# A change to a kernel

A Trainium2 kernel in raw Bass for eight cores. Each change is traced through the code before it is run; then its result is given, and at the end why.

## The inputs

From the reference program:

~~~python
kernel_name = 'mk_sandwich_d1_jaxref_r8_0d72cb'
_drawn_inputs = setup_inputs
def setup_inputs(seed: int=0):
    np.random.seed(seed)
    _w = jnp.asarray
    def _L0_attn_setup():
        import jax, jax.numpy as jnp
        import numpy as np
        HEADS = 16
        DIM_HEAD = 64
        key = jax.random.key(seed)
        ks = jax.random.split(key, 5)
        b, n, dim = (4, 256, 128)
        return {'x': jax.random.normal(ks[0], (b, n, dim), dtype=jnp.float32), 'Wq': jax.random.normal(ks[1], (dim, HEADS * DIM_HEAD), dtype=jnp.float32) * dim ** (-0.5), 'Wkv': jax.random.normal(ks[2], (dim, DIM_HEAD), dtype=jnp.float32) * dim ** (-0.5), 'null_kv': jax.random.normal(ks[3], (DIM_HEAD,), dtype=jnp.float32), 'Wout': jax.random.normal(ks[4], (HEADS * DIM_HEAD, dim), dtype=jnp.float32) * (HEADS * DIM_HEAD) ** (-0.5)}
    _L0_attn_in = _L0_attn_setup()
    def _L0_ffn_setup():
        import jax, jax.numpy as jnp
        import numpy as np
        DIM = 128
        HIDDEN = 512
        E = 8
        K = 2
        def _ffn_hidden(h, multiple_of=32):
            h = int(2 * h / 3)
            return multiple_of * ((h + multiple_of - 1) // multiple_of)
        EXP_HID = _ffn_hidden(HIDDEN)
        SH_HID = _ffn_hidden(HIDDEN // 2)
        def _swiglu(t, a, b, c):
            return jax.nn.silu(t @ a) * (t @ c) @ b
        key = jax.random.key(seed)
        ks = jax.random.split(key, 8)
        def xavier(k, shape, fan_in, fan_out):
            lim = np.sqrt(6.0 / (fan_in + fan_out)).astype(np.float32)
            return jax.random.uniform(k, shape, jnp.float32, -lim, lim)
        return {'x': jax.random.normal(ks[0], (2, 256, DIM), jnp.float32), 'gate_w': xavier(ks[1], (E, DIM), DIM, E), 'w1': xavier(ks[2], (E, DIM, EXP_HID), DIM, EXP_HID), 'w2': xavier(ks[3], (E, EXP_HID, DIM), EXP_HID, DIM), 'w3': xavier(ks[4], (E, DIM, EXP_HID), DIM, EXP_HID), 'sw1': xavier(ks[5], (DIM, SH_HID), DIM, SH_HID), 'sw2': xavier(ks[6], (SH_HID, DIM), SH_HID, DIM), 'sw3': xavier(ks[7], (DIM, SH_HID), DIM, SH_HID)}
    _L0_ffn_in = _L0_ffn_setup()
    _d = {'L0_attn_x': _L0_attn_in['x'], 'L0_attn_Wq': _L0_attn_in['Wq'], 'L0_attn_Wkv': _L0_attn_in['Wkv'], 'L0_attn_null_kv': _L0_attn_in['null_kv'], 'L0_attn_Wout': _L0_attn_in['Wout'], 'L0_ffn_gate_w': _L0_ffn_in['gate_w'], 'L0_ffn_w1': _L0_ffn_in['w1'], 'L0_ffn_w2': _L0_ffn_in['w2'], 'L0_ffn_w3': _L0_ffn_in['w3'], 'L0_ffn_sw1': _L0_ffn_in['sw1'], 'L0_ffn_sw2': _L0_ffn_in['sw2'], 'L0_ffn_sw3': _L0_ffn_in['sw3']}
    _x0 = _d['L0_attn_x']
    _d['L0_attn_x'] = jax.random.normal(jax.random.fold_in(jax.random.key(seed), 1), (2, 1024, 128), dtype=_x0.dtype)
    del _x0
    return _d
def setup_inputs(seed=0):
    import zlib
    import numpy as np
    out = dict(_drawn_inputs(seed))
    spreads = {}
    factors = {}
    for name, (base, spread) in spreads.items():
        noise = np.random.default_rng([zlib.crc32(name.encode()), seed]).standard_normal(out[name].shape)
        drawn = base * np.exp(spread * noise) if base else spread * noise
        out[name] = jnp.asarray(drawn.astype(out[name].dtype))
    for name, factor in factors.items():
        out[name] = (out[name] * factor).astype(out[name].dtype)
    return out
~~~

## The kernel

This version passes the check below. Parts that the changes do not touch are left out, as marked.

~~~python
from contextlib import ExitStack
import numpy as np
import concourse.bass as bass
from concourse import mybir
F32 = mybir.dt.float32
F32R = mybir.dt.float32r
BF16 = mybir.dt.bfloat16
ALU = mybir.AluOpType
ACT = mybir.ActivationFunctionType
AX_X = mybir.AxisListType.X
CORES = 8
P = 128
CH = 512
EPS = 1e-5
MASKED = -1.0e38
LOWEST = -3.0e38
def pieces_of_hidden(experts, hid, shared_hid):
    shared = [(c, min(P, shared_hid - c), None) for c in range(0, shared_hid, P)]
    pieces = shared[:1]
    owners = []
    for c in range(0, experts * hid, P):
        owner = (c // hid, (c + P - 1) // hid)
        if owner[0] != owner[1] or owner not in owners:
            owners.append(owner)
        pieces.append((shared_hid + c, P, len(owners) - 1))
    return pieces + shared[1:]
def wide_parts(p, dh, experts, tiles, heads, group):
    def spans(sizes):
        ends = np.cumsum(sizes)
        return [(int(e) - n, int(e)) for e, n in zip(ends, sizes)]
    return spans([p, 2 * dh, experts, 1, tiles]), spans([p, heads * group, p + 2, heads * tiles])
def gate_patterns(experts, hid):
    patterns = []
    for c in range(0, experts * hid, P):
        owner = (c + np.arange(P)) // hid
        if owner[0] != owner[-1] or not patterns or patterns[-1][-1] != owner[0] or patterns[-1][0] != owner[0]:
            patterns.append(owner)
    return patterns
def sandwich_layer(nc, x_own, x_keys, wq, wide_f, wide_b, wout, w_up, sw2, w2, select, out):
    TOK, D = x_own.shape
    N = x_keys.shape[0]
    DH = 64
    HEADS = wq.shape[1] // DH
    QH = 4
    QUADS = HEADS // QH
    PAIRS = HEADS // 2
    KB = N // P
    STRIDE = N // TOK
    TB = TOK // P
    GQ = P // QH
    E = select.shape[0] - DH
    UNITS_UP = w_up.shape[2]
    SHID = sw2.shape[0]
    HID = w2.shape[0] // E
    K_SCALE = float(DH) ** -0.5
    assert D == P and DH == 64 and N == 2 * CH and TB == 2 and GQ * KB == TOK and KB == 8
    PIECES = pieces_of_hidden(E, HID, SHID)
    NPC = len(PIECES)
    SHARED = [i for i, (_, _, gate) in enumerate(PIECES) if gate is None]
    gated = {i: n for n, i in enumerate(i for i in range(NPC) if i not in SHARED)}
    GATES = select.shape[1]
    COLS = QH * TOK
    HALF = COLS // 2
    ORDER = [[0], [1, 7], [2, 6], [3, 5], [4]]
    BLOCKED = [[(0, 0), (1, 0), (3, 0)], [(2, 0)], [(0, 1), (1, 1)], [(2, 1), (3, 1)], [(4, 1), (6, 1)],
# ... lines 66 to 75 left out
    S, NPB, QB = len(steps), 3, 3
    start.append(S)
    LQ = start[QUADS - 1]
    WEIGH_AT = [(0,), (), (1, 2), (), (3, 4)]
    BLOCK_STEPS = 2
    def total(parts):
        return sum(QH * (t1 - t0) for _, t0, t1 in parts)
    def others(s):
        return [part for part in steps[s][1] if part[0]]
    def first_tile_of(s):
        q, end = steps[s][0], steps[s][1][0][2]
        return next(i for i in range(start[q], start[q + 1]) if steps[i][1][0][0] == 0 and steps[i][1][0][2] == end)
    def edge_groups(s):
        q = steps[s][0]
        if s == start[q + 1] - 1:
            return (KB // 2, KB) if q == QUADS - 1 else (0, KB)
        return (0, KB // 2) if s == LQ + BLOCK_STEPS - 1 else None
# ... lines 93 to 102 left out
    units = []
    for g in range(KB):
        seen = P * (g + 1) + 2
# ... lines 106 to 111 left out
    U = len(units)
    SLOTS = 1 + max(u[3] for u in units)
    MB = 3
    FIRST_FILL = {1: ["max"] * 3, 2: ["max"] * 5, 3: ["max"] * 5 + ["q"], 4: ["max"] * 1, 5: ["mt"]}
    WARM = (24, 3, 3, 8)
    FILL = {0: ["max"] * 4, 1: ["max"] * 4 + ["q"], 2: ["max"] * 5, 3: ["max", "den", "mt"], 4: []}
# ... lines 118 to 135 left out
    HALF_UNITS, TURN_AT = sum(u[0] < KB // 2 for u in units), 7
# ... lines 137 to 141 left out
    uses += [("o", QUADS - 1, 1), ("den", QUADS - 1, 0), ("proj", QUADS - 1, 0)]
    use_no = {u: n for n, u in enumerate(uses)}
    KEYS_AT_A_TIME = ((0, KB // 4), (KB // 4, KB // 2), (KB // 2, KB))
    NORM_ENGINE = ["dve", "dve", "act", "dve"] * 2
    NORM_NO = [NORM_ENGINE[:t + 1].count(engine) for t, engine in enumerate(NORM_ENGINE)]
    NCHUNK = 8
    CW = UNITS_UP // NCHUNK
    assert CW * NCHUNK == UNITS_UP
    with ExitStack() as ctx:
        def sb(name, shape, dt=F32):
            return ctx.enter_context(nc.sbuf_tensor(name, shape, dt))
        def sem(name):
            return ctx.enter_context(nc.semaphore(name))
# ... lines 155 to 160 left out
        std, rstd, shift = sb("std", [P, KB]), sb("rstd", [P, KB]), sb("shift", [P, KB])
        wide_sb, wideb_sb = sb("wide_sb", [P, wide_f.shape[1]]), sb("wideb_sb", [P, wide_b.shape[1]], BF16)
        parts_f, parts_b = wide_parts(P, DH, E, KB, QH, GQ)
        ident, wkv_raw, gate_raw, null_col, delta_sb = (wide_sb[:, a:b] for a, b in parts_f)
        identb, maskt, maskn, maske = (wideb_sb[:, a:b] for a, b in parts_b)
        key_scale = sb("key_scale", [P, DH])
        eps_sb, scratch = sb("eps_sb", [P, 1]), sb("scratch", [1, 8])
        wkv_hi, wkv_lo = sb("wkv_hi", [P, 2 * DH], F32R), sb("wkv_lo", [P, 2 * DH], F32R)
        kf = sb("kf", [DH, N + 2])
        keys_both = sb("keys_both", [P, 2, N + 2], F32R)
        k_hi, k_lo = keys_both[:, 0, :], keys_both[:, 1, :]
        v_sb, v_edge = sb("v_sb", [P, KB, DH]), sb("v_edge", [KB, DH])
        q_split = sb("q_split", [P, QB, COLS], F32R)
        q_hi = sb("q_hi", [P, 2, COLS], F32R)
        probs = sb("probs", [P, NPB, COLS])
        probs_edge = sb("probs_edge", [KB, 2, KB * QH])
        psums = sb("psums", [P, 2, COLS])
        wq_raw = psums[:].rearrange("p q n -> p (q n)")[:, 0:HEADS * DH]
        m_part, m_all = sb("m_part", [P, KB, SLOTS]), sb("m_all", [P, KB])
        den_t, inv_16, inv = sb("den_t", [P, CH]), sb("inv_16", [P, CH // 32]), sb("inv", [P, CH])
        minus_ident = sb("minus_ident", [P, 3 * DH], F32R)
        o_sb = sb("o_sb", [P, 2, HALF])
        heads_out = sb("heads_out", [P, PAIRS, TOK])
        wout_sb = sb("wout_sb", [P, PAIRS, D])
        gate_hi, gate_lo = sb("gate_hi", [P, E], F32R), sb("gate_lo", [P, E], F32R)
        x_sum, x_mean, x_rest = sb("x_sum", [P, TB, 1]), sb("x_mean", [P, TB, 1]), sb("x_rest", [P, TB, D])
        x1_rest, x1 = sb("x1_rest", [P, TB, D]), sb("x1", [P, TB, D])
        w_sum, take_mean = sb("w_sum", [P, PAIRS, 1]), sb("take_mean", [P, P])
        squares, square_sum = sb("squares", [P, D]), sb("square_sum", [P, 3 * TB])
        logits, rest, comb = sb("logits", [P, TB, E]), sb("rest", [P, TB, E]), sb("comb", [P, TB, E])
        top, low = sb("top", [P, TB, 8]), sb("low", [P, TB])
        comb_t = sb("comb_t", [DH + E, TOK], F32R)
        sel = sb("sel", [DH + E, GATES, P], F32R)
        sel_raw = heads_out[:].rearrange("p a n -> p (a n)")[0:DH + E, 0:GATES * P]
        comb_wide = sb("comb_wide", [P, GATES, TOK])
        NRAW = 4
        wu_raw = sb("wu_raw", [P, NRAW, 2, CW])
# ... lines 198 to 202 left out
        BEHIND = min(NPC - 1, early_pieces.shape[1] - NPC)
        assert BEHIND + keys_pieces.shape[1] >= NPC and all(rows == P for _, rows, _ in PIECES[:-1])
        def down_low_part(i0, i1):
            return early_pieces[:, NPC + i0:NPC + i1, :] if i1 <= BEHIND else keys_pieces[:, i0 - BEHIND:i1 - BEHIND, :]
        NH, NHS = NPB * COLS // TOK, 2 * COLS // TOK
        hidden_hi, hidden_lo = [part[:, 0:2].rearrange("p q (c n) -> p (q c) n", n=TOK) for part in (q_hi, q_split)]
        down_sb = sb("down_sb", [P, TOK])
        silu_sb = xk_sb[:].rearrange("p t d -> p (t d)")[:, 0:3 * TOK].rearrange("p (i n) -> p i n", n=TOK)
        hidden = probs[:].rearrange("p s (c n) -> p (s c) n", n=TOK)
        result = sb("result", [P, TB, D])
        scores = ctx.enter_context(nc.psum_tensor("scores", [P, 2, 2, CH], F32))
        o_ps = ctx.enter_context(nc.psum_tensor("o_ps", [P, CH], F32))
        misc = ctx.enter_context(nc.psum_tensor("misc", [P, MB, CH], F32))
# ... lines 216 to 234 left out
        unit_filled, unit_max, m_ready = sem("unit_filled"), sem("unit_max"), sem("m_ready")
# ... lines 236 to 252 left out
        KV_BANKS, V_BANKS = (scores[:, 1, 1, :], o_ps[:]), (o_ps[:], scores[0:KB, 1, 1, 0:DH])
        O_LAST, DEN_LAST = [misc[:, use_no[kind, QUADS - 1, i] % MB, :] for kind, i in (("o", 1), ("den", 0))]
        O_BANKS = (o_ps[:], O_LAST)
        PROJ_BANKS = (misc[:, use_no["proj", QUADS - 1, 0] % MB, :], scores[:, 0, 0, :])
        TURN_BANKS = [scores[:, 1, t, 0:P] for t in range(TB)]
        LOGIT_BANK, WIDE_BANKS = DEN_LAST, (PROJ_BANKS[0], O_LAST)
        DOWN_BANK = o_ps[:, 0:TOK]
        END_BANKS = (DEN_LAST[:, 0:D], PROJ_BANKS[0][:, 0:D])
        def step_cols(s):
            return scores[:, s % 2, :, :].rearrange("p b n -> p (b n)")
        def query_bank(q):
            return misc[:, use_no["q", q, 0] % MB, :] if q else scores[:, 1, 0, :]
        def queries_of(part, q, odd):
            return part[:, q % QB, :].rearrange("p (g r a n) -> p r a g n", g=KB, r=2, n=GQ)[:, odd]
        def rounded_queries(q):
            return q_split if q else q_hi
        def pairs_of(bank):
            return bank.rearrange("p (a g n) -> p a g n", a=QH // 2, g=KB)
        def parity_of(part, odd):
            return part.rearrange("p (g r n) -> p g r n", r=2, n=GQ * QH // 2)[:, :, odd]
        def own_tokens(part):
            return part.rearrange("p (k n) -> p k n", k=KB)[:, :, 0:GQ]
        def up_bank(i):
            bank = O_LAST
            if i != UP_BANKS:
                n = i - (i > UP_BANKS)
                bank = scores[:, n // 2 % 2, n % 2, :]
            return bank.rearrange("p (m n) -> p m n", m=2)
        def chunk(c):
            return slice(c * CW, (c + 1) * CW)
        HIGH_AT = {1: (0, 1), 3: (2,), 4: (3,), 7: (4,), 9: (5,), 12: (6,), 14: (7,)}
        LOW_ON_POOL = {3: 2, 5: 3, 8: 4, 10: 5}
        LOW_FIRST = 2
        COPY_AT = 2
        UP_BANKS, WIDEN_AT = 4, 6
        FIRST_AT = (9, 10)
        LAG, SEL_AT = 10, 5
        SPLIT_LAG, SPLIT_END, CLOSING = 7, 3, 6
# ... lines 291 to 294 left out
        DOWN_CUT = [(0, BEHIND), (BEHIND, 2 * BEHIND), (2 * BEHIND, NPC - 1), (NPC - 1, NPC)]
        DOWN_AT = {LQ - 4: (0,), LQ - 2: (1,), LQ - 1: (2, 3)}
        QW = QH * DH
        def chunks_for(i):
            c0, rows, _ = PIECES[i]
            return (c0 + rows - 1) // CW + 1
        def tiles_of(engine, tiles=range(KB)):
            return [t for t in tiles if NORM_ENGINE[t] == engine]
        def add_up(eng, s):
            q = steps[s][0]
            eng.wait_ge(probs_ready, s + 1)
            eng.wait_ge(av_done, first_tile_of(s) + 1)
            off, n = 0, sums_after[s] - len(others(s))
            for kb, t0, t1 in others(s):
                w = QH * (t1 - t0)
                eng.wait_ge(summed, n) if n else None
                acc = psums[:, q % 2, QH * t0:QH * t1]
                eng.tensor_tensor(acc, acc, probs[:, step_no[s] % NPB, off:off + w], ALU.add).then_inc(summed, 1)
                off, n = off + w, n + 1
        @block.sync
        def _(sp):
# ... lines 316 to 322 left out
            for c in range(NCHUNK):
# ... lines 324 to 327 left out
                if c == NRAW:
                    for i in SHARED:
                        c0, rows, _ = PIECES[i]
                        sp.dma_start(down_w[0:rows, i, :], sw2[c0:c0 + rows, :]).then_inc(down_loaded, 16)
                    sp.dma_start(down_w[:, min(gated):max(gated) + 1, :], w2.rearrange("(i p) d -> p i d", p=P)
                                 ).then_inc(down_loaded, 16)
# ... lines 334 to 340 left out
        DOWN_LOADS = 16 * (len(SHARED) + 1)
        @block.gpsimd
        def _(pool):
            pool.memset(key_scale[:], K_SCALE)
            pool.memset(eps_sb[:], EPS).then_inc(eps_ready, 1)
            pool.memset(m_all[:], 0.0)
            pool.memset(m_part[:], LOWEST).then_inc(consts_ready, 1)
            pool.memset(q_hi[:].bitcast(F32), 0.0).then_inc(rows_cleared, 1)
            def low(n, low_part, raw, high):
                pool.wait_ge(weights_high, n)
                pool.tensor_tensor(low_part, raw, high.bitcast(F32), ALU.subtract).then_inc(weights_low, 1)
            def low_experts(c):
                pool.wait_ge(up_high, c + 1)
                pool.tensor_tensor(wu_lo[:, :, chunk(c)], wu_raw[:, c % NRAW, :, :],
                                   wu_hi[:, :, chunk(c)].bitcast(F32), ALU.subtract).then_inc(up_low, 1)
# ... lines 356 to 372 left out
            for s in range(LQ):
# ... lines 374 to 376 left out
                if s == start[q + 1] - 1:
                    pool.wait_ge(summed, sums_after[s])
                    pool.wait_ge(edge_ready, q + 1)
                    ends = psums[0:KB, q % 2, GQ - 1::GQ]
                    pool.tensor_tensor(ends, ends, probs_edge[:, q % 2, :], ALU.add).then_inc(sums_ready, 1)
                if s in LOW_ON_POOL:
                    low_experts(LOW_ON_POOL[s])
# ... lines 384 to 397 left out
            pool.wait_ge(mean_ready, 1)
            pool.tensor_tensor(x1[:], x1_rest[:], x_mean[:].broadcast_to([P, TB, D]), ALU.add).then_inc(x1_done, 1)
            for i, (_, rows, gate) in enumerate(PIECES):
                if gate is None:
# ... lines 402 to 407 left out
        def _(act):
            def deviations(n, first, tiles):
                act.wait_ge(var_ready, n)
                act.activation(std[:, first:first + tiles], mv[:, first:first + tiles, 1], ACT.Sqrt, bias=eps_sb[:]
                               ).then_inc(sqrt_done, 1)
            def sum_squares(n, src):
                act.activation(squares[:], src, ACT.Square, accum_out=square_sum[:, n:n + 1]).then_inc(squared, 1)
                act.wait_ge(squared, n + 1)
            def square_roots(n, end):
                act.activation(std[:, n:end], square_sum[:, n:end], ACT.Sqrt, bias=eps_sb[:], scale=1.0 / D
                               ).then_inc(sqrt_done, 1)
            def load_table(n, func):
                act.activation(scratch[:, n:n + 1], eps_sb[0:1, :], func).then_inc(tables_set, 1)
            def high_tokens(n, dst, bank):
                act.wait_ge(turned, n)
                act.activation(dst, bank, ACT.Copy).then_inc(t_high, 1)
            def high_queries(q):
                bank = pairs_of(query_bank(q))
                act.wait_ge(q_filled, q + 1)
                if q == 0:
                    act.wait_ge(rows_cleared, 1)
                for odd in range(2 if q else 1):
                    act.activation(queries_of(rounded_queries(q), q, odd)[0:DH], bank[odd * DH:(odd + 1) * DH], ACT.Copy
                                   ).then_inc(q_high, 1)
            def copy_queries(q):
                act.wait_ge(q_high, 2 * (q + 1))
                act.activation(q_hi[0:DH, q % 2, :], q_split[0:DH, q % QB, :].bitcast(F32), ACT.Copy
                               ).then_inc(q_copied, 1)
            def high_experts(c):
                act.wait_ge(up_loaded[c], 16)
                act.activation(wu_hi[:, :, chunk(c)], wu_raw[:, c % NRAW, :, :], ACT.Copy).then_inc(up_high, 1)
            def high_down(n):
                if n == 0:
                    act.wait_ge(down_loaded, DOWN_LOADS)
                    act.wait_ge(q_filled, QUADS)
                i0, i1 = DOWN_CUT[n]
                rows = PIECES[i0][1]
                act.activation(down_hi[0:rows, i0:i1, :], down_w[0:rows, i0:i1, :], ACT.Copy).then_inc(down_high, 1)
            def take_heads(q, src, dst):
                if q >= 2:
                    act.wait_ge(o_done, q - 1)
                act.activation(dst, src, ACT.Copy).then_inc(o_copied, 1)
            act.wait_ge(eps_ready, 1)
            load_table(0, ACT.Sqrt)
            def normalized(h):
                act.wait_ge(shift_ready, h + 1)
                for t in tiles_of("act", range(h * KB // 2, (h + 1) * KB // 2)):
                    act.activation(xn[:, t, :], xk_sb[:, t, :], ACT.Identity, bias=shift[:, t:t + 1],
                                   scale=rstd[:, t:t + 1]).then_inc(norm_act, 1)
            deviations(1, 0, KB // 2)
            act.wait_ge(wide_loaded, 16)
            act.activation(wkv_hi[:], wkv_raw, ACT.Copy).then_inc(weights_high, 1)
            act.activation(minus_ident[0:DH, DH:2 * DH], ident[0:DH, 0:DH], ACT.Copy, scale=-1.0).then_inc(minus_ready, 1)
            normalized(0)
            deviations(2, KB // 2, KB // 2)
# ... lines 463 to 465 left out
            high_tokens(1, xk_hi[:, 0:CH], scores[:, 0, 0, :])
            act.activation(kf[:, 0:1], null_col[0:DH, :], ACT.Copy, scale=K_SCALE).then_inc(kv_copied, 1)
            act.activation(k_hi[:, 0:1], null_col, ACT.Copy, scale=K_SCALE).then_inc(kv_high, 1)
            high_tokens(2, xk_hi[:, CH:], scores[:, 0, 1, :])
            act.wait_ge(wq_rest_loaded, 16)
            act.activation(wq_hi[:, QW:], wq_raw[:, QW:], ACT.Copy).then_inc(weights_high, 1)
            def high_keys(h):
                act.wait_ge(kv_filled, h + 1)
                act.activation(k_hi[:, 1 + h * CH:1 + (h + 1) * CH], KV_BANKS[h], ACT.Copy, scale=K_SCALE
                               ).then_inc(kv_high, 1)
# ... lines 476 to 531 left out
            act.wait_ge(x_summed, 1)
            act.activation(x_mean[:], x_sum[:], ACT.Copy, scale=1.0 / D).then_inc(mean_ready, 1)
            for t in range(TB):
                act.wait_ge(proj_filled, t + 1)
# ... lines 536 to 546 left out
            def silu(i):
                rows = PIECES[i][1]
                act.wait_ge(up_filled, i + 1)
                if i >= 3:
                    act.wait_ge(hidden_ready, i - 2)
                act.activation(silu_sb[0:rows, i % 3, :], up_bank(i)[0:rows, 0, :], ACT.Silu).then_inc(silu_done, 1)
            def high_hidden(i):
                rows, gate = PIECES[i][1:]
                if gate is None:
                    act.wait_ge(hidden_ready, i + 1)
                else:
                    act.wait_ge(scaled, gated[i] + 1)
                if i >= NHS:
                    act.wait_ge(down_done, i - NHS + 1)
                act.activation(hidden_hi[0:rows, i % NHS, :], hidden[0:rows, i % NH, :], ACT.Copy
                               ).then_inc(hidden_high, 1)
# ... lines 563 to 586 left out
        def _(pe):
            def take(use):
                n = use_no[use]
                if n >= MB:
                    kind, q, i = uses[n - MB]
                    if kind == "q":
                        pe.wait_ge(q_low, 2 * (q + 1))
                    elif kind == "max":
                        pe.wait_ge(unit_max, U * q + i + 1)
                    elif kind == "mt":
                        pe.wait_ge(rows_ready, 2 * q + i + 1)
                    else:
                        pe.wait_ge(den_turned, q + 1)
                return misc[:, n % MB, :]
            def queries(q):
                bank = take(("q", q, 0)) if q else query_bank(0)
                for weights, tokens in ((wq_hi, xk_hi), (wq_lo, xk_hi), (wq_hi, xk_lo)):
                    if q == 0:
                        pe.wait_ge(t_high if tokens is xk_hi else t_low, 2)
                    for j in range(2):
                        mm = pe.matmul(bank[:, j * TOK:(j + 1) * TOK], weights[:, (2 * q + j) * P:(2 * q + j + 1) * P],
                                       own_tokens(tokens), start=j == 0 and weights is wq_hi and tokens is xk_hi,
                                       stop=tokens is xk_lo, skip_group_check=True)
                mm.then_inc(q_filled, 1)
            def maximum_unit(q, i):
                g, c0, n, _, masked = units[i]
                queries_now = q_split[:, q % QB, :] if q else q_hi[:, 0, :]
                if i == 0:
                    pe.wait_ge(q_low if q else q_high, 2 * (q + 1))
                if q == 0:
                    pe.wait_ge(kv_high, 2 if c0 + n <= CH else 3)
                bank = take(("max", q, i))
                mm = pe.matmul(bank[:, 0:n], queries_now[:, g * P:(g + 1) * P], k_hi[:, c0:c0 + n], start=True,
                               stop=True)
                if masked:
                    mm = pe.matmul(bank[:, n - P - 2:n], identb, maskn, start=False, stop=True,
                                   skip_group_check=True)
                mm.then_inc(unit_filled, 1)
            def turn_maxima(q, half=1):
                pe.wait_ge(m_ready, q + half + 1)
                bank = take(("mt", q, half))
                pe.matmul(bank[DH:DH + KB, 0:P], m_all[:], ident, start=True, stop=True).then_inc(mt_filled, 1)
            def denominators(q):
                pe.wait_ge(sums_ready, q + 1)
                bank = take(("den", q, 0))
                for odd in range(2):
                    mm = pe.matmul(bank[odd * DH:(odd + 1) * DH, :], key_scale[:], parity_of(psums[:, q % 2, :], odd),
                                   start=True, stop=True, skip_group_check=True)
                mm.then_inc(den_filled, 1)
            def score(s):
                q, parts = steps[s]
                par, pos = q % 2, place[s]
                if pos == 0:
                    pe.wait_ge(q_low, 2 * (q + 1))
                if q == 0 and pos in (0, BLOCK_STEPS):
# ... lines 642 to 647 left out
                for kb, t0, t1 in parts:
                    end, col, masked = at + QH * (t1 - t0), QH * t0, t0 == GQ * kb
                    while at < end:
                        n = min(end, (at // CH + 1) * CH) - at
                        made.append((kb, step_cols(s)[:, at:at + n], slice(col, col + n), masked, at % CH == 0))
                        at, col, masked = at + n, col + n, False
                def high(kb, dst, cols, masked, first):
                    pe.matmul(dst, k_hi[:, kb * P:(kb + 1) * P], q_split[:, q % QB, cols], start=first, stop=False,
                              skip_group_check=True)
                def low(kb, dst, cols, masked, first):
                    mm = pe.matmul(dst, k_lo[:, kb * P:(kb + 1) * P], q_hi[:, par, cols], start=False,
                                   stop=True, skip_group_check=True)
                    if masked:
                        mm = pe.matmul(dst[:, 0:P], identb, maskt, start=False, stop=True, skip_group_check=True)
                    return mm
                second = any(t1 > P for _, _, t1 in parts)
                if pos == 0 or s in (BLOCK_STEPS, LQ + BLOCK_STEPS):
# ... lines 665 to 670 left out
                    for part in made:
                        pe.wait_ge(rows_ready, 2 * q + (2 if part[2].stop > COLS // 2 else 1))
                        mm = low(*part)
                else:
# ... lines 675 to 687 left out
            def edge_of(q, g0, g1, odd):
                return probs_edge[:, q % 2, QH * g0:QH * g1].rearrange("p (g r a) -> p g r a", r=2, a=QH // 2)[:, :, odd]
# ... lines 690 to 712 left out
            def denominators_of_edge(g0, g1):
                for odd in range(2):
                    mm = pe.matmul(DEN_LAST[odd * DH:(odd + 1) * DH, P // 2 * g0 + GQ - 1:P // 2 * g1:GQ],
                                   key_scale[0:KB, :], edge_of(QUADS - 1, g0, g1, odd), start=False, stop=True,
                                   skip_group_check=True)
                return mm
            def denominators_of_block(t):
                q, half = QUADS - 1, slice(t * HALF // 2, (t + 1) * HALF // 2)
                pe.wait_ge(summed, sums_after[LQ + BLOCK_STEPS - 1 if t == 0 else S - 1])
                if t == 0:
                    take(("den", q, 0))
                else:
                    pe.wait_ge(den_turned, QUADS)
                for odd in range(2):
                    mm = pe.matmul(DEN_LAST[odd * DH:(odd + 1) * DH, half], key_scale[:],
                                   parity_of(psums[:, q % 2, t * HALF:(t + 1) * HALF], odd), start=True, stop=False,
                                   skip_group_check=True)
                return denominators_of_edge(0, KB // 2) if t == 0 else mm
            def denominators_of_last_step():
                q, off = QUADS - 1, 0
                for kb, t0, t1 in others(S - 1):
                    w = QH * (t1 - t0)
                    for odd in range(2):
                        pe.matmul(DEN_LAST[odd * DH:(odd + 1) * DH, QH // 2 * t0:QH // 2 * t1], key_scale[:],
                                  parity_of(probs[:, step_no[S - 1] % NPB, off:off + w], odd), start=False, stop=True,
                                  skip_group_check=True)
                    off += w
                return denominators_of_edge(KB // 2, KB)
            def project(t, pairs, done=False):
                for p in pairs:
                    mm = pe.matmul(PROJ_BANKS[t][:, 0:D], heads_out[:, p, t * P:(t + 1) * P], wout_sb[:, p, :],
                                   start=p == 0, stop=p == PAIRS - 1)
                if done:
                    mm.then_inc(proj_filled, 1)
            def keep_warm(n, bank):
                some = key_scale[:].bitcast(BF16)
                for _ in range(n):
                    pe.matmul(bank.rearrange("p (j n) -> p j n", j=CH // P), some,
                              some.unsqueeze(1).broadcast_to([P, CH // P, P]), start=True, stop=True,
                              skip_group_check=True)
# ... lines 753 to 755 left out
            for t in range(KB):
                pe.wait_ge(norm_act if NORM_ENGINE[t] == "act" else norm_done, NORM_NO[t])
                mm = pe.transpose(scores[:, 0, t * P // CH, t * P % CH:t * P % CH + P], xn[:, t, :], ident)
                if (t + 1) * P % CH == 0:
                    mm.then_inc(turned, 1)
            def keys_of(h, weights, tokens, first=False, last=False):
                return pe.matmul(KV_BANKS[h], weights[:], tokens[:, h * CH:(h + 1) * CH], start=first, stop=last)
            pe.wait_ge(weights_low, 1)
# ... lines 764 to 802 left out
            weigh(1)
            def make(q, pos, part):
                for kind, of, i in fill_of(q).get(pos, [])[part]:
                    if kind == "q":
                        queries(of)
                    elif kind == "max":
                        maximum_unit(of, i)
                    elif kind == "mt":
                        turn_maxima(of)
                    else:
                        denominators(of)
# ... lines 814 to 842 left out
            def logits_of(t, parts):
                for tokens, gate in parts:
                    mm = pe.matmul(LOGIT_BANK[:, t * E:(t + 1) * E], tokens[:, t * P:(t + 1) * P], gate[:],
                                   start=t == 0 and tokens is xo_hi and gate is gate_hi, stop=tokens is xo_lo,
                                   skip_group_check=True)
                return mm
            def turn_tokens(t):
                pe.wait_ge(norm_done, len(tiles_of("dve")) + t + 1)
                pe.transpose(TURN_BANKS[t], xn[:, t, :], ident).then_inc(turned, 1)
# ... lines 852 to 880 left out
            def down(i):
                rows = PIECES[i][1]
                parts = ((down_hi[:, i, :], hidden_hi, hidden_high),
                         (down_low_part(i, i + 1)[:, 0, :], hidden_hi, hidden_high),
                         (down_hi[:, i, :], hidden_lo, hidden_low))
                for n, (weights, units_part, ready) in enumerate(parts):
                    pe.wait_ge(ready, i + 1)
                    mm = pe.matmul(DOWN_BANK, weights[0:rows], units_part[0:rows, i % NHS, :],
                                   start=i == 0 and n == 0, stop=i == NPC - 1 and n == len(parts) - 1)
                mm.then_inc(down_done, 1)
            def spread_gate():
                pe.wait_ge(comb_ready, 1)
                for t in range(TB):
                    mm = pe.transpose(WIDE_BANKS[0][0:E, t * P:(t + 1) * P], comb[:, t, :], ident)
                mm.then_inc(comb_turned, 1)
            def widen(k):
                pe.wait_ge(comb_low, 1)
                pe.wait_ge(sel_ready, 1)
                if k >= 2:
                    pe.wait_ge(wide_copied, k - 1)
                elif k == 1:
                    pe.wait_ge(hidden_ready, UP_BANKS + 1)
                for j in range(2):
                    mm = pe.matmul(WIDE_BANKS[k % 2][:, j * TOK:(j + 1) * TOK], sel[:, 2 * k + j, :], comb_t[:],
                                   start=True, stop=True)
                mm.then_inc(wide_filled, 1)
# ... lines 907 to 923 left out
        def _(dve):
            links = [0]
            def link(ins):
                links[0] += 1
                ins.then_inc(vec, 1)
                dve.wait_ge(vec, links[0])
            def aggregate(first, tiles):
                for t in range(first, first + tiles):
                    done = dve.bn_aggr(mv[:, t, :], stats[:, t, :])
                done.then_inc(var_ready, 1)
            def low_tokens(n, dst, bank, high):
                dve.wait_ge(t_high, n)
                dve.tensor_tensor(dst, bank, high.bitcast(F32), ALU.subtract).then_inc(t_low, 1)
            def low_queries(q):
                bank = pairs_of(query_bank(q))
                for odd in range(2):
                    part = queries_of(q_split, q, odd)
                    dve.wait_ge(q_high, 2 * q + odd + 1)
                    dve.tensor_tensor(part[DH:P], bank[odd * DH:(odd + 1) * DH], part[0:DH].bitcast(F32),
                                      ALU.subtract).then_inc(q_low, 1)
            def maxima(q, i):
                g, _, n, slot, _ = units[i]
                dve.wait_ge(unit_filled, U * q + i + 1)
                if i == 0 and q:
                    dve.wait_ge(m_ready, q + 1)
                dve.tensor_reduce(m_part[:, g, slot:slot + 1], misc[:, use_no["max", q, i] % MB, 0:n], AX_X, ALU.max
                                  ).then_inc(unit_max, 1)
            def whole_maxima(q, groups=slice(0, KB), n=U):
                dve.wait_ge(unit_max, U * q + n)
                if q or groups.start:
                    dve.wait_ge(mt_filled, q + 1 if q else 1)
                dve.tensor_reduce(m_all[:, groups], m_part[:, groups, :], AX_X, ALU.max).then_inc(m_ready, 1)
            def spread_rows(q, half):
                turned_max = misc[DH:DH + KB, use_no["mt", q, half if q == 0 else 1] % MB, 0:P]
                dve.wait_ge(mt_filled, half + 1 if q == 0 else q + 2)
                if q >= 2:
                    dve.wait_ge(scores_ready, start[q - 1])
                if q < 2 and half == 0:
                    dve.wait_ge(rows_cleared, 1)
                rows = q_hi[DH:DH + KB, q % 2, :].rearrange("p (g n) -> p g n", g=KB)
                groups = slice(half * KB // 2, (half + 1) * KB // 2)
                dve.tensor_tensor(rows[:, groups, :], turned_max.unsqueeze(1).broadcast_to([KB, KB // 2, P]),
                                  delta_sb[DH:DH + KB, groups].unsqueeze(2).broadcast_to([KB, KB // 2, P]), ALU.mult
                                  ).then_inc(rows_ready, 1)
            def normalize(n, bank, cols, pairs, tokens, source, copied):
                small = slice(cols.start // 32, cols.stop // 32)
                dve.wait_ge(den_filled, n + 1)
                dve.transpose(den_t[:, cols], bank[:, cols]).then_inc(den_turned, 1)
                dve.wait_ge(den_turned, n + 1)
                dve.reciprocal(inv_16[:, small], den_t[:, cols.start:cols.stop:32]).then_inc(inv_small, 1)
# ... lines 974 to 982 left out
                if n == 0:
                    dve.wait_ge(sel_ready, 1)
                heads, scale = [part.rearrange("p (g a n) -> p a g n", a=QH // 2, n=GQ) for part in (source, inv[:, cols])]
                dve.tensor_tensor(heads_out[:, pairs, tokens].rearrange("p a (g n) -> p a g n", n=GQ), heads, scale,
                                  ALU.mult).then_inc(o_done, 1)
            def normalize_quad(q):
                normalize(q, misc[:, use_no["den", q, 0] % MB, :], slice(0, HALF), slice(2 * q, 2 * q + 2),
                          slice(0, TOK), o_sb[:, q % 2, :], True)
            def normalize_block(t):
                half = slice(t * HALF // 2, (t + 1) * HALF // 2)
                normalize(QUADS - 1 + t, DEN_LAST, half, slice(PAIRS - 2, PAIRS), slice(t * P, (t + 1) * P),
                          O_BANKS[t][:, half], False)
            def without_mean(dst, src, total, rows):
                return dve.scalar_tensor_tensor(out=dst, in0=total.broadcast_to([P, rows, D]), scalar=-1.0 / D, in1=src,
                                                op0=ALU.mult, op1=ALU.add)
# ... lines 998 to 1004 left out
            dve.memset(comb_t[:].bitcast(F32), 0.0).then_inc(consts_ready, 1)
            def statistics(part):
                dve.wait_ge(keys_loaded[part], 16)
                for t in range(*KEYS_AT_A_TIME[part]):
                    done = dve.bn_stats(stats[:, t, :], xk_sb[:, t, :])
                return done
            def scales(h):
                half = slice(h * HK, (h + 1) * HK)
                dve.wait_ge(sqrt_done, h + 1)
                dve.reciprocal(rstd[:, half], std[:, half]).then_inc(rstd_ready, 1)
                dve.wait_ge(rstd_ready, h + 1)
                dve.scalar_tensor_tensor(out=shift[:, half], in0=mv[:, half, 0], scalar=-1.0, in1=rstd[:, half],
                                         op0=ALU.mult, op1=ALU.mult).then_inc(shift_ready, 1)
            HK = KB // 2
# ... lines 1019 to 1048 left out
            for q in range(QUADS - 1):
                if q == 1:
                    dve.wait_ge(wout_loaded, 16)
                    link(dve.tensor_reduce(w_sum[:], wout_sb[:], AX_X, ALU.add))
                    dve.wait_ge(own_loaded, 16)
                    dve.tensor_reduce(x_sum[:], x_sb[:], AX_X, ALU.add).then_inc(x_summed, 1)
                    dve.wait_ge(x_summed, 1)
                work = [use for pos, made in sorted(fill_of(q).items()) for use in made]
# ... lines 1057 to 1071 left out
            def reciprocals(n, done, end):
                dve.wait_ge(sqrt_done, done)
                link(dve.reciprocal(rstd[:, n:end], std[:, n:end]))
            def norm_of_heads(t):
                n = 2 * t
                reciprocals(n, 3 + n, n + 1)
                dve.scalar_tensor_tensor(out=x1_rest[:, t, :], in0=PROJ_BANKS[t][:, 0:D], scalar=rstd[:, n:n + 1],
                                         in1=x_rest[:, t, :], op0=ALU.mult, op1=ALU.add).then_inc(x1_ready, 1)
            def norm_of_residual(t):
                n = 2 * t + 1
                reciprocals(n, 3 + n, n + 1)
                dve.tensor_scalar(xn[:, t, :], x1_rest[:, t, :], rstd[:, n:n + 1], None, ALU.mult
                                  ).then_inc(norm_done, 1)
# ... lines 1085 to 1117 left out
            def product(i):
                rows = PIECES[i][1]
                dve.wait_ge(silu_done, i + 1)
                if i >= NH:
                    dve.wait_ge(hidden_low, i - NH + 1)
                dve.tensor_tensor(hidden[0:rows, i % NH, :], silu_sb[0:rows, i % 3, :], up_bank(i)[0:rows, 1, :],
                                  ALU.mult).then_inc(hidden_ready, 1)
            def low_hidden(i):
                rows = PIECES[i][1]
                dve.wait_ge(hidden_high, i + 1)
                dve.tensor_tensor(hidden_lo[0:rows, i % NHS, :], hidden[0:rows, i % NH, :],
                                  hidden_hi[0:rows, i % NHS, :].bitcast(F32), ALU.subtract).then_inc(hidden_low, 1)
# ... lines 1130 to 1139 left out
            for t in range(TB):
                reciprocals(2 * TB + t, 3 + 2 * TB + t, 2 * TB + t + 1)
                dve.scalar_tensor_tensor(out=result[:, t, :], in0=END_BANKS[t],
                                         scalar=rstd[:, 2 * TB + t:2 * TB + t + 1], in1=x1[:, t, :], op0=ALU.mult,
                                         op1=ALU.add).then_inc(result_ready, 1)
def kernel(L0_attn_x, L0_attn_Wq, L0_attn_Wkv, L0_attn_null_kv, L0_attn_Wout, L0_ffn_gate_w, L0_ffn_w1, L0_ffn_w2,
           L0_ffn_w3, L0_ffn_sw1, L0_ffn_sw2, L0_ffn_sw3):
# ... lines 1147 to 1151 left out
    B, N, D = x.shape
    per = CORES // B
    E, _, HID = L0_ffn_w1.shape
    QH, KB = 4, N // P
    GQ = P // QH
    def side_by_side(shared, w):
        return np.concatenate([np.asarray(shared), np.asarray(w).transpose(1, 0, 2).reshape(D, E * HID)], axis=1)
    patterns = gate_patterns(E, HID)
    DH = np.asarray(L0_attn_null_kv).shape[0]
    select = np.zeros((DH + E, len(patterns), P), np.float32)
    for g, owner in enumerate(patterns):
        for half in (0, DH):
            select[half + owner, g, np.arange(P)] = 1
    same = {
        "wq": np.asarray(L0_attn_Wq),
        "wide_f": None, "wide_b": None, "wout": np.asarray(L0_attn_Wout),
        "w_up": np.ascontiguousarray(np.stack([side_by_side(L0_ffn_sw1, L0_ffn_w1),
                                               side_by_side(L0_ffn_sw3, L0_ffn_w3)], axis=1)),
        "sw2": np.asarray(L0_ffn_sw2), "w2": np.asarray(L0_ffn_w2).reshape(E * HID, D), "select": select,
    }
    null = np.asarray(L0_attn_null_kv)
    spans_f, spans_b = wide_parts(P, DH, E, KB, QH, GQ)
    def wide(spans, parts, dtype):
        a = np.zeros((P, spans[-1][1]), dtype)
        for (c0, c1), (r0, part) in zip(spans, parts):
            a[r0:r0 + part.shape[0], c0:c1] = part
        return a
    wkv = np.asarray(L0_attn_Wkv)
    same["wide_f"] = wide(spans_f, [(0, np.eye(P)), (0, np.concatenate([wkv, wkv], axis=1)),
                                    (0, np.asarray(L0_ffn_gate_w).T), (0, np.concatenate([null, null])[:, None]),
                                    (DH, -np.eye(KB))], np.float32)
    in_maps = []
    for core in range(CORES):
        b, c = divmod(core, per)
        tile = np.arange(P).reshape(GQ, per)
        tile = np.concatenate([tile[:, c], np.delete(tile, c, axis=1).ravel()])
        seen = np.concatenate([tile[-1:] - P, tile, tile[:1] + P])
        query = per * np.tile(np.arange(GQ), QH) + c
        mask_t = np.where(seen[:P, None] > query[None, :], MASKED, 0)
        mask_n = np.where(seen[None, :] > query[:, None], MASKED, 0)
        mask_e = np.where((tile[-1] <= per * (GQ - 1) + c) & (np.repeat(np.eye(KB), QH, axis=1) > 0), 0, MASKED)
        order = (np.arange(0, N, P)[:, None] + tile).ravel()
        in_maps.append({
            "x_own": np.ascontiguousarray(x[b, c::per]), "x_keys": x[b, order], **same,
            "wide_b": wide(spans_b, [(0, np.eye(P)), (0, mask_t), (0, mask_n), (0, mask_e)], bf16),
        })
    nc = bacc.Bacc("TRN2", target_bir_lowering=False, num_devices=CORES)
    args = [nc.dram_tensor(name, a.shape, mybir.dt.from_np(a.dtype), kind="ExternalInput").ap()
            for name, a in in_maps[0].items()]
    args.append(nc.dram_tensor("out", (N // per, D), F32, kind="ExternalOutput").ap())
    sandwich_layer(nc, *args)
    r = run_bass_kernel_spmd(nc, in_maps, core_ids=list(range(CORES)))
    y = np.empty(x.shape, np.float32)
    for core in range(CORES):
        b, c = divmod(core, per)
        y[b, c::per] = r.results[core]["out"]
    return y
~~~

## The check

Each version is built for the chip and then run in the instruction-level simulator with its race detector on. The run must end, and the outputs must be finite and agree with the reference within bounds. A version can fail by a data race, a semaphore race, a deadlock, NaN or inf, wrong values, a read of memory that it has not written, or a refusal by the build. The simulator fills memory that was never written with NaN and refuses most reads of bytes that still belong to an earlier tile.

## Change 1, to the kernel above

~~~diff
--- before.py
+++ after.py
@@ -28,7 +28,7 @@
     def spans(sizes):
         ends = np.cumsum(sizes)
         return [(int(e) - n, int(e)) for e, n in zip(ends, sizes)]
-    return spans([p, 2 * dh, experts, 1, tiles]), spans([p, heads * group, p + 2, heads * tiles])
+    return spans([p, 2 * dh, experts, 1, tiles]), spans([p, heads * group, 3 * p + 2, heads * tiles])
 def gate_patterns(experts, hid):
     patterns = []
     for c in range(0, experts * hid, P):
@@ -609,7 +609,7 @@
                                        stop=tokens is xk_lo, skip_group_check=True)
                 mm.then_inc(q_filled, 1)
             def maximum_unit(q, i):
-                g, c0, n, _, masked = units[i]
+                g, c0, n, _, _ = units[i]
                 queries_now = q_split[:, q % QB, :] if q else q_hi[:, 0, :]
                 if i == 0:
                     pe.wait_ge(q_low if q else q_high, 2 * (q + 1))
@@ -618,9 +618,6 @@
                 bank = take(("max", q, i))
                 mm = pe.matmul(bank[:, 0:n], queries_now[:, g * P:(g + 1) * P], k_hi[:, c0:c0 + n], start=True,
                                stop=True)
-                if masked:
-                    mm = pe.matmul(bank[:, n - P - 2:n], identb, maskn, start=False, stop=True,
-                                   skip_group_check=True)
                 mm.then_inc(unit_filled, 1)
             def turn_maxima(q, half=1):
                 pe.wait_ge(m_ready, q + half + 1)
@@ -942,12 +939,17 @@
                     dve.tensor_tensor(part[DH:P], bank[odd * DH:(odd + 1) * DH], part[0:DH].bitcast(F32),
                                       ALU.subtract).then_inc(q_low, 1)
             def maxima(q, i):
-                g, _, n, slot, _ = units[i]
+                g, _, n, slot, masked = units[i]
                 dve.wait_ge(unit_filled, U * q + i + 1)
                 if i == 0 and q:
                     dve.wait_ge(m_ready, q + 1)
-                dve.tensor_reduce(m_part[:, g, slot:slot + 1], misc[:, use_no["max", q, i] % MB, 0:n], AX_X, ALU.max
-                                  ).then_inc(unit_max, 1)
+                part, bank = m_part[:, g, slot:slot + 1], misc[:, use_no["max", q, i] % MB, 0:n]
+                if masked:
+                    dve.tensor_tensor_reduce(out=bank, in0=bank, in1=maskn[:, 3 * P + 2 - n:], scale=1.0,
+                                             scalar=LOWEST, op0=ALU.add, op1=ALU.max, accum_out=part
+                                             ).then_inc(unit_max, 1)
+                else:
+                    dve.tensor_reduce(part, bank, AX_X, ALU.max).then_inc(unit_max, 1)
             def whole_maxima(q, groups=slice(0, KB), n=U):
                 dve.wait_ge(unit_max, U * q + n)
                 if q or groups.start:
@@ -1188,7 +1190,7 @@
         seen = np.concatenate([tile[-1:] - P, tile, tile[:1] + P])
         query = per * np.tile(np.arange(GQ), QH) + c
         mask_t = np.where(seen[:P, None] > query[None, :], MASKED, 0)
-        mask_n = np.where(seen[None, :] > query[:, None], MASKED, 0)
+        mask_n = np.concatenate([np.zeros((P, 2 * P)), np.where(seen[None, :] > query[:, None], MASKED, 0)], axis=1)
         mask_e = np.where((tile[-1] <= per * (GQ - 1) + c) & (np.repeat(np.eye(KB), QH, axis=1) > 0), 0, MASKED)
         order = (np.arange(0, N, P)[:, None] + tile).ravel()
         in_maps.append({
~~~

### Trace

1. The hunks in order.
 - `wide_parts`: the third bf16 span grows from `p + 2` = 130 to `3 * p + 2` = 386 columns, so `wideb_sb` widens and `maske` moves.
 - `maximum_unit`: the unpacked `masked` is dropped.
 - `maximum_unit`: the PE matmul of `identb` by `maskn` into `bank[:, n - P - 2:n]` goes; `unit_filled` now rides on the key matmul.
 - `maxima`: masked units use `tensor_tensor_reduce` on the Vector queue, reading a `misc` bank and `maskn`, writing the bank and `m_part`, incrementing `unit_max`.
 - host `mask_n`: 256 zero columns are put in front of the old 130.

2. Host and device layouts. `wide_parts` serves both sides. Spans_b before: 128, 130 and KB*QH = 32 columns after the first 128. Now they are [0,128), [128,256), [256,642), [642,674). The host array is (128, 256+130) = (128, 386) and goes into `a[r0:r0 + part.shape[0], c0:c1]`, 386 wide. `mask_e` has 32 columns at 642:674. `wideb_sb` takes its width from `wide_f`/`wide_b` shapes, here `wide_b.shape[1]` = 674. The unpacking into `identb, maskt, maskn, maske` stays at four names. The layouts agree.

3. Is the mask slice always of width n? The slice is `maskn[:, 3 * P + 2 - n:]`, from 386-n to 386, so it needs n ≤ 386 on masked units. The unit-making lines are partly left out; `seen = P * (g + 1) + 2` is printed: 130, 258, 386, 514, 642, 770, 898, 1026. A bank holds 512 columns. The fills give the count: `FIRST_FILL` has 3+5+5+1 = 14 maxima, `FILL` has 4+4+5+1 = 14. One unit for each of g = 0..2, two for g = 3..6, three for g = 7 makes 3+8+3 = 14, which agrees. With g = 0, 1, 2 the widths are 130, 258, 386, starting the slice at 256, 128, 0. For 514 a last piece of 258 fits, for 770 a last piece of 386, for 898 a last piece of 386 beside 512, for 1026 a last piece of 258. These tails are not printed, but every group allows a tail of at most 386, and the old slice `n - P - 2:n` requires n ≥ 130. A tail of 512 would give a negative start and a shape mismatch; no printed line produces one.

4. Does the mask still fall on the same columns? Old: the last 130 columns of the unit. New: slice column j maps to `maskn` column 386-n+j; the nonzero part begins at 256, so j = n-130. For n = 258: 128. For n = 386: 256. For n = 130: 0. Same columns, zeros elsewhere. The row index is the query partition on both paths, since `identb` passed rows through unchanged. The added value is the bf16 rounding of -1.0e38 both times, and the sum with a score is finite in fp32. `scale=1.0`, ADD, then max from `LOWEST` = -3.0e38, which lies under every masked score; at least the null column is open.

5. Who writes `maskn` before the Vector queue reads it? Its DMA completion must be ordered before the read, and at q = 0 `maxima` waits only on `unit_filled`. In the version before, unit 0 (g = 0, seen = 130, one unit, whose whole width is the 130 masked columns) had PE read `identb` and `maskn`. `maximum_unit` contains no load wait, so PE's wait for that DMA stands earlier in PE program order, in left-out lines. The diff removes no wait. Order: DMA → PE's wait → unit 0 matmul → `unit_filled` 1 → `dve.wait_ge(unit_filled, U * q + i + 1)` = 1. The read is ordered transitively. That rests on the earlier version having needed the wait and not on any seen text of it.

6. Are the operands legal? in0 is fp32 PSUM and in1 is bf16 SBUF: one tensor input from PSUM, while the Trainium skill's PSUM page says a second one would read as zeros. The output is fp32 into PSUM, a 4-byte dtype, allowed for the Vector engine. The bank width n ≤ 512 lies inside one bank. The bf16 start 386-n is at a 2-byte multiple. There is only one SBUF tensor input, so the differing-quadrant hang does not apply. `accum_out` is [P, 1] fp32 in SBUF.

7. In-place writing: `out=bank, in0=bank`, same pattern. Can a later element be clobbered before it is read? in0 and out step together element by element, and a PSUM operand excludes the two-port mode that splits the pattern. Each element is read before its own result lands.

8. Does the new PSUM write collide with PE? At q = 0, unit 0 takes use n on bank n % 3. The use three later calls `take`: for kind "max" it does `pe.wait_ge(unit_max, U * q + i + 1)`, e.g. 1 for unit 0 and 28 for the last unit of q = 1. `unit_max` is on the instruction that writes the bank, so the refill follows its completion. Use of the other two banks touches other banks. Forward: the matmul's `unit_filled` precedes the Vector access, and that matmul followed the previous tenant's release (`q_low`, `rows_ready`, `den_turned`). The q bank's ACT reader is covered because `low_queries` waits for `q_high`. For the last quad, "den" passes through `take`, while the code for "o" and "proj" is partly left out; the old PE-write against Vector-read needed the same order.

9. Semaphore counts. `unit_filled` still rises once per unit: 14 per quad, and for q = 3, 56 at the end. `unit_max` also rises once on either branch, so `whole_maxima`'s `U * q + n` is unchanged. PE loses no wait with the removed block. The next matmul with `start=True` resets the bits, and Vector writes do not alter them.

10. `m_part` reuse. For q ≥ 1 the first unit waits `m_ready` q + 1, set by the previous `whole_maxima`; slots are distinct inside a quad, and the reader waits for `unit_max`. The neighbours on the Vector queue therefore see a completed accumulator. The initial memset's order against unit 0 is unchanged.

11. Space: `wideb_sb` grows 256 × 2 = 512 bytes per partition. Several buffers are in left-out lines, so the total cannot be formed; the growth is small.

12. Weighing: no fault follows from the printed lines. The riskiest access is the Vector read of `maskn`, closed by `dve.wait_ge(unit_filled, U * q + i + 1)` behind PE's own load wait. What remains open is an unprinted masked unit wider than 386, and a build refusal over space or the new instruction. The forecast is a pass.

Verdict before the run: it passes the check (chance of passing: 77 in 100).

### Result

The version passed the check.

## Why change 1 passed

A near version failed with a data race:

~~~text
RaceCondition: Single-core race (core 0)
WRITE(masked_scores) without proper synchronization with prior op WRITE(masked_scores) which is DVE instruction #38, but this WRITE is only synchronized with DVE instructions through #37.
[cut]
~~~

From that version to this one:

~~~diff
--- before.py
+++ after.py
@@ -177,5 +177,4 @@
         psums = sb("psums", [P, 2, COLS])
         wq_raw = psums[:].rearrange("p q n -> p (q n)")[:, 0:HEADS * DH]
-        masked_scores = sb("masked_scores", [P, 3 * P + 2])
         m_part, m_all = sb("m_part", [P, KB, SLOTS]), sb("m_all", [P, KB])
         den_t, inv_16, inv = sb("den_t", [P, CH]), sb("inv_16", [P, CH // 32]), sb("inv", [P, CH])
@@ -947,5 +946,5 @@
                 part, bank = m_part[:, g, slot:slot + 1], misc[:, use_no["max", q, i] % MB, 0:n]
                 if masked:
-                    dve.tensor_tensor_reduce(out=masked_scores[:, 0:n], in0=bank, in1=maskn[:, 3 * P + 2 - n:], scale=1.0,
+                    dve.tensor_tensor_reduce(out=bank, in0=bank, in1=maskn[:, 3 * P + 2 - n:], scale=1.0,
                                              scalar=LOWEST, op0=ALU.add, op1=ALU.max, accum_out=part
                                              ).then_inc(unit_max, 1)
~~~

The place where this could most easily have broken is the full-width output that `tensor_tensor_reduce` must write beside its accumulator. With `out=bank, in0=bank`, that output lands in the `misc` bank the unit already owns. Consecutive uses go to different banks, `use_no[...] % MB` with `MB` = 3. A bank returns to a later unit only after PE's `take` has run `pe.wait_ge(unit_max, U * q + i + 1)` for its former maxima tenant, and the Vector write then waits `dve.wait_ge(unit_filled, U * q + i + 1)`. So two Vector writes of one bank are joined through PE, and the increment sits on the writing instruction itself.

The near version sent the output to one shared `masked_scores[:, 0:n]`. Its message names WRITE against WRITE on `masked_scores`, the earlier being DVE instruction #38, with synchronization only through #37. The later id is cut, but the repair removes every mention of `masked_scores` and only its `tensor_tensor_reduce` line writes that buffer, so both writes are that instruction, for two masked units. `unit_filled` orders such a write after its own matmul, not after the previous unit's Vector instruction. The rule, from the message, is that two overlapping writes of the same buffer on the Vector engine still need a wait that covers the earlier one's completion, or an explicit drain. The differing lines remove that shared buffer and send the output to the unit's own bank, and change nothing else.

On a chip. No chip run of this version is shown, and a pass in the simulator leaves that open.

The trace in hindsight. Steps 7 and 8 decided it: in-place output, and the bank handed on only through `take`. Step 5's "PE's wait for that DMA", which step 12 calls "PE's own load wait", lies in left-out lines and was inferred. Step 3's tail widths are also a guess from `seen`; the pass settles that no built masked unit exceeds 386 columns and that the build accepts the instruction. Step 10's "The neighbours on the Vector queue therefore see a completed accumulator" is too wide: `dve.wait_ge(m_ready, q + 1)` stands under `if i == 0 and q`, so neighbouring units within a quad are not ordered by it; distinct slots of `m_part` protect them, as that step also says. Counts recomputed hold: 14 units per quad, 56 in all, 674 columns, 512 bytes.

To carry over. When a reduction is replaced by an instruction that also writes a full-width output, check where that output goes: a scratch buffer shared by successive Vector instructions needs, between overlapping writes, a wait that covers the earlier one's completion or an explicit drain, while a rotating bank is safe if its hand-over already waits for that instruction.
